# Per-batch first layer norm and bias add spread over the attention pipeline's opening slots, per-tile slot hand-over for dispatch, and expert groups of twelve blocks

A Trainium2 kernel in raw Bass, reviewed for correctness before it was run.

## The reference

~~~python
import numpy as np
import jax
import jax.numpy as jnp
def _softmax(x, axis=-1):
    return jax.nn.softmax(x, axis=axis)
def _gelu(x):
    return jax.nn.gelu(x, approximate=True)
def _silu(x):
    return jax.nn.silu(x)
def _sigmoid(x):
    return jax.nn.sigmoid(x)
def _layernorm(x, axis=-1, eps=1e-05):
    m = jnp.mean(x, axis=axis, keepdims=True)
    v = jnp.var(x, axis=axis, keepdims=True)
    return (x - m) / jnp.sqrt(v + eps)
def _scatter_add(tgt, idx, src, axis=0):
    return tgt.at[idx].add(src)
def _segment_sum(src, seg, n):
    return jax.ops.segment_sum(src, seg, n)
kernel_name = 'mk_seq_preln_d1_jaxref_r8_30298d'
def setup_inputs(seed: int=0):
    np.random.seed(seed)
    _w = jnp.asarray
    def _L0_attn_setup():
        import jax, jax.numpy as jnp
        import numpy as np
        D_MODEL = 128
        N_HEADS = 16
        D_HEAD = D_MODEL // N_HEADS
        B, L = (2, 256)
        key = jax.random.key(seed)
        ks = jax.random.split(key, 9)
        s = 1.0 / np.sqrt(D_MODEL)
        inp = {'x': jax.random.normal(ks[0], (B, L, D_MODEL), dtype=jnp.float32)}
        for i, name in enumerate(['wq', 'wk', 'wv', 'wo']):
            inp[name + '_w'] = jax.random.normal(ks[1 + 2 * i], (D_MODEL, D_MODEL), dtype=jnp.float32) * s
            inp[name + '_b'] = jax.random.normal(ks[2 + 2 * i], (D_MODEL,), dtype=jnp.float32) * 0.01
        return inp
    _L0_attn_in = _L0_attn_setup()
    def _L0_ffn_setup():
        import jax, jax.numpy as jnp
        import numpy as np
        NUM_EXPERTS = 8
        TOP_K = 2
        key = jax.random.key(seed)
        ks = jax.random.split(key, 6)
        B, S, D, H, E = (4, 128, 128, 256, NUM_EXPERTS)
        x = jax.random.normal(ks[0], (B, S, D), dtype=jnp.float32)
        Wg = jax.random.normal(ks[1], (D, E), dtype=jnp.float32) * 0.02
        W1 = jax.random.normal(ks[2], (E, D, H), dtype=jnp.float32) * 0.02
        b1 = jax.random.normal(ks[3], (E, H), dtype=jnp.float32) * 0.02
        W2 = jax.random.normal(ks[4], (E, H, D), dtype=jnp.float32) * 0.02
        b2 = jax.random.normal(ks[5], (E, D), dtype=jnp.float32) * 0.02
        return {'x': x, 'Wg': Wg, 'W1': W1, 'b1': b1, 'W2': W2, 'b2': b2}
    _L0_ffn_in = _L0_ffn_setup()
    _d = {'L0_attn_x': _L0_attn_in['x'], 'L0_attn_wq_w': _L0_attn_in['wq_w'], 'L0_attn_wq_b': _L0_attn_in['wq_b'], 'L0_attn_wk_w': _L0_attn_in['wk_w'], 'L0_attn_wk_b': _L0_attn_in['wk_b'], 'L0_attn_wv_w': _L0_attn_in['wv_w'], 'L0_attn_wv_b': _L0_attn_in['wv_b'], 'L0_attn_wo_w': _L0_attn_in['wo_w'], 'L0_attn_wo_b': _L0_attn_in['wo_b'], 'L0_ffn_Wg': _L0_ffn_in['Wg'], 'L0_ffn_W1': _L0_ffn_in['W1'], 'L0_ffn_b1': _L0_ffn_in['b1'], 'L0_ffn_W2': _L0_ffn_in['W2'], 'L0_ffn_b2': _L0_ffn_in['b2']}
    _x0 = _d['L0_attn_x']
    _d['L0_attn_x'] = jax.random.normal(jax.random.fold_in(jax.random.key(seed), 1), (8, 512, 128), dtype=_x0.dtype)
    del _x0
    return _d
def reference(L0_attn_x, L0_attn_wq_w, L0_attn_wq_b, L0_attn_wk_w, L0_attn_wk_b, L0_attn_wv_w, L0_attn_wv_b, L0_attn_wo_w, L0_attn_wo_b, L0_ffn_Wg, L0_ffn_W1, L0_ffn_b1, L0_ffn_W2, L0_ffn_b2):
    def _L0_attn_ref(x, wq_w, wq_b, wk_w, wk_b, wv_w, wv_b, wo_w, wo_b):
        import jax, jax.numpy as jnp
        import numpy as np
        D_MODEL = 128
        N_HEADS = 16
        D_HEAD = D_MODEL // N_HEADS
        B, L = (2, 256)
        b, l, d = x.shape
        h, dh = (N_HEADS, D_HEAD)
        def proj(w, bias):
            return (jnp.einsum('bld,ed->ble', x, w) + bias).reshape(b, l, h, dh).transpose(0, 2, 1, 3)
        Q, K, V = (proj(wq_w, wq_b), proj(wk_w, wk_b), proj(wv_w, wv_b))
        scores = jnp.einsum('bhld,bhsd->bhls', Q, K)
        causal = jnp.tril(jnp.ones((l, l), dtype=scores.dtype))
        out = jnp.einsum('bhls,bhsd->bhld', scores * causal, V)
        out = out.transpose(0, 2, 1, 3).reshape(b, l, d)
        return jnp.einsum('bld,ed->ble', out, wo_w) + wo_b
    def _L0_ffn_ref(x, Wg, W1, b1, W2, b2):
        import jax, jax.numpy as jnp
        import numpy as np
        NUM_EXPERTS = 8
        TOP_K = 2
        B, S, D = x.shape
        E, _, H = W1.shape
        OUT = W2.shape[2]
        xm = x.reshape(-1, D)
        logits = xm @ Wg
        probs = jax.nn.softmax(logits, axis=-1)
        topk_p, topk_i = jax.lax.top_k(probs, TOP_K)
        flat_e = topk_i.reshape(-1)
        flat_p = topk_p.reshape(-1)
        order = jnp.argsort(flat_e)
        tok_idx = order // TOP_K
        e_sorted = flat_e[order]
        p_sorted = flat_p[order]
        xs = xm[tok_idx]
        y = jnp.zeros((xs.shape[0], OUT), dtype=xs.dtype)
        for e in range(E):
            h = jax.nn.relu(xs @ W1[e] + b1[e])
            ye = h @ W2[e] + b2[e]
            m = (e_sorted == e)[:, None].astype(xs.dtype)
            y = y + m * ye
        y = y * p_sorted[:, None]
        out = jnp.zeros((B * S, OUT), dtype=y.dtype).at[tok_idx].add(y)
        return out.reshape(B, S, OUT)
    x = L0_attn_x
    x = x + _L0_attn_ref(_layernorm(x, axis=-1), L0_attn_wq_w, L0_attn_wq_b, L0_attn_wk_w, L0_attn_wk_b, L0_attn_wv_w, L0_attn_wv_b, L0_attn_wo_w, L0_attn_wo_b)
    x = x + _L0_ffn_ref(_layernorm(x, axis=-1), L0_ffn_Wg, L0_ffn_W1, L0_ffn_b1, L0_ffn_W2, L0_ffn_b2)
    return x
_drawn_inputs = setup_inputs
def setup_inputs(seed=0):
    import zlib
    import numpy as np
    out = dict(_drawn_inputs(seed))
    spreads = {}
    factors = {'L0_attn_wq_b': 5.877,
     'L0_attn_wk_b': 8.0,
     'L0_attn_wv_b': 8.0,
     'L0_attn_wo_b': 200.0,
     'L0_ffn_Wg': 21.42,
     'L0_ffn_W1': 24.238,
     'L0_ffn_b1': 178.831,
     'L0_ffn_W2': 8.0,
     'L0_ffn_b2': 200.0}
    for name, (base, spread) in spreads.items():
        noise = np.random.default_rng([zlib.crc32(name.encode()), seed]).standard_normal(out[name].shape)
        drawn = base * np.exp(spread * noise) if base else spread * noise
        out[name] = jnp.asarray(drawn.astype(out[name].dtype))
    for name, factor in factors.items():
        out[name] = (out[name] * factor).astype(out[name].dtype)
    return out
~~~

## The kernel before

This version passed the check below.

Parts that the change does not touch are left out, as marked.

~~~python
from contextlib import ExitStack
import concourse.bass as bass
from concourse import mybir
ALU = mybir.AluOpType
ACT = mybir.ActivationFunctionType
AX_X = mybir.AxisListType.X
F32 = mybir.dt.float32
BF16 = mybir.dt.bfloat16
I32 = mybir.dt.int32
U32 = mybir.dt.uint32
P = 128
HEADS = 16
DH = P // HEADS
EPS = 1e-5
def wait(eng, sem, value, most=None):
    if isinstance(value, int):
        value = value if most is None else min(value, most)
        if value <= 0:
            return
    eng.wait_ge(sem, value)
def run_slots(eng, stages, n_tiles, group, at_group=None):
    deepest = max(lag for lag, _ in stages)
    first = -(-deepest // group) * group + group
    for s in range(first):
        if at_group and s % group == 0:
            at_group(s // group)
        for lag, stage in stages:
            if s >= lag:
                stage((s - lag) // group, (s - lag) % group)
    with eng.Fori(first // group, n_tiles // group) as i:
        if at_group:
            at_group(i)
        for t in range(group):
            for lag, stage in stages:
                stage(i + (t - lag) // group, (t - lag) % group)
    for s in range(n_tiles, n_tiles + deepest):
        if at_group and s % group == 0:
            at_group(s // group)
        for lag, stage in stages:
            if s - lag < n_tiles:
                stage((s - lag) // group, (s - lag) % group)
def preln_linear_attention_moe(nc, x, w_qkv, b_qkv, b_q, w_o, b_o, w_gate, w1, b1, w2, b2, out):
    B, L, D = x.shape
    E, _, H = w1.shape
    T = L // P
    N = B * T
    TOKENS = N * P
    HC = H // P
    OUTER = D * DH
    K = 2
    ROW = D + 4
    REGION = TOKENS + P
    PAD_BLOCK = E * REGION
    NOWHERE = K * TOKENS
    G = 8
    HIDDEN, OUTPUT = 1, 3
    BLOCKS = -(-((K * TOKENS + E * (P - 1)) // P) // G) * G
    assert D == P and T == 4 and H == HC * P
    with ExitStack() as ctx:
        def sb(name, shape, dt=F32):
            return ctx.enter_context(nc.sbuf_tensor(name, shape, dt))
        def sem(name):
            return ctx.enter_context(nc.semaphore(name))
        dispatched = nc.dram_tensor("dispatched", [PAD_BLOCK + P, ROW], F32, kind="Internal").ap()
        returned = nc.dram_tensor("returned", [K * TOKENS, D], F32, kind="Internal").ap()
        ident = sb("ident", [P, P])
        causal = sb("causal", [P, P])
        earlier = sb("earlier", [P, P], BF16)
        ones = sb("ones", [P, P], BF16)
        headmask = sb("headmask", [P, P])
        eps = sb("eps", [P, 1])
        dest_in = sb("dest_in", [P, T, K])
        dest_from = sb("dest_from", [P, B])
        expert_no = sb("expert_no", [P, E])
        region_of = sb("region_of", [P, E])
        block_no = sb("block_no", [1, BLOCKS])
        block_row = sb("block_row", [1, BLOCKS])
        padding = sb("padding", [P, ROW])
        wqkv_sb = sb("wqkv_sb", [P, 3 * D])
        bqkv_bc = sb("bqkv_bc", [P, 3 * D])
        bq_col = sb("bq_col", [P, 1])
        wo_sb = sb("wo_sb", [P, D])
        bo_bc = sb("bo_bc", [P, D])
        wg_sb = sb("wg_sb", [P, E])
        w1_sb = sb("w1_sb", [P, E * H])
        b1_bc = sb("b1_bc", [P, E * H])
        w2_sb = sb("w2_sb", [P, HC, E * D])
        b2_bc = sb("b2_bc", [P, E * D])
        x_sb = sb("x_sb", [P, N * D])
        x2_sb = sb("x2_sb", [P, N * D])
        stats = sb("stats", [P, N, 6])
        mv = sb("mv", [P, N, 2])
        std = sb("std", [P, N])
        norm = sb("norm", [P, N * 2])
        back = sb("back", [P, N * K * D])
        chosen = sb("chosen", [P, N * K])
# ... lines 97 to 127 left out
        slot_f = sb("slot_f", [P, T, K])
        slot_next = sb("slot_next", [P, T * K], I32)
        slot = sb("slot", [P, T * K], I32)
        cnt_i = sb("cnt_i", [1, E], I32)
        end_row = sb("end_row", [1, E], I32)
# ... lines 133 to 148 left out
        ps = ctx.enter_context(nc.psum_tensor("ps", [P, 8, 512], F32))
# ... lines 150 to 164 left out
        consts, passed = sem("consts"), sem("passed")
        x_in = [sem(f"x_in{b}") for b in range(B)]
        w_att, w_ffn = sem("w_att"), sem("w_ffn")
        stats_raw, stats_done, std_done, rstd_done, norm_done = sem("stats_raw"), sem("stats_done"), sem("std_done"), sem("rstd_done"), sem("norm_done")
        xn_done, T1_done, xnT_done = sem("xn_done"), sem("T1_done"), sem("xnT_done")
        qkv_mm, qT_done, qkv_done = sem("qkv_mm"), sem("qT_done"), sem("qkv_done")
        outer_done, run_done, kv_done, state_done = sem("outer_done"), sem("run_done"), sem("kv_done"), sem("state_done")
        prod_done, o_done, oT_mm, oT_done = sem("prod_done"), sem("o_done"), sem("oT_mm"), sem("oT_done")
        att_mm, xb_done, x2_done = sem("att_mm"), sem("xb_done"), sem("x2_done")
        stats2_raw, stats2_done, std2_done, rstd2_done, norm2_done = (
            sem("stats2_raw"), sem("stats2_done"), sem("std2_done"), sem("rstd2_done"), sem("norm2_done"))
# ... lines 176 to 180 left out
        psum_done, before_done, before_h_done = sem("psum_done"), sem("before_done"), sem("before_h_done")
        place_done, placeof_done, slotf_done, slot_done = sem("place_done"), sem("placeof_done"), sem("slotf_done"), sem("slot_done")
        slots_taken = sem("slots_taken")
        dispatch_done = [sem(f"dispatch_done{t}") for t in range(T)]
        cnt_mm, table_step, end_row_done, table_done, pads_done = sem("cnt_mm"), sem("table_step"), sem("end_row_done"), sem("table_done"), sem("pads_done")
        xt_in = [sem(f"xt_in{t}") for t in range(G)]
        TX_done, xT_done, z_mm, z_done, TH_done, hT_done, y_mm, y_done = (
            sem("TX_done"), sem("xT_done"), sem("z_mm"), sem("z_done"), sem("TH_done"), sem("hT_done"), sem("y_mm"), sem("y_done"))
        dest_done = sem("dest_done")
        return_done = [sem(f"return_done{t}") for t in range(G)]
        back_in = [sem(f"back_in{b}") for b in range(B)]
        first_added, both_added = sem("first_added"), sem("both_added")
        stored = sem("stored")
        def tile(buf, b, t):
            return buf[:, bass.ds((T * b + t) * P, P)]
        def norm_at(buf, b, t, w):
            return buf[:, bass.ds((T * b + t) * 2 + w, 1)]
        def bcast(ap):
            return ap.partition_broadcast(P)
        x_t = x.rearrange("b (t p) d -> b p t d", p=P)
        out_t = out.rearrange("b (t p) d -> b p t d", p=P)
        back_t = returned.rearrange("(b t p k) d -> b p t (k d)", b=B, t=T, k=K)
        N_FILLS = 14
        N_CONSTS = N_FILLS + 11
        block = ctx.enter_context(nc.Block())
        def apart(eng):
            eng.sem_inc(passed, 1)
        def read(engine, numbers, most):
            return nc.values_load_multi_w_load_instructions(
                numbers, engines=[engine], min_val=0, max_val=most,
                skip_runtime_bounds_check_because="the table's steps bound them")[1]
        @block.sync
        def _(sp):
            def load_x(b):
                return sp.dma_start(x_sb[:, b * T * D:(b + 1) * T * D].rearrange("p (t d) -> p t d", t=T), x_t[b])
            for b in range(B):
                load_x(b).then_inc(x_in[b], 16)
            sp.dma_start(wqkv_sb[:, :], w_qkv).then_inc(w_att, 16)
            sp.dma_start(bqkv_bc[:, :], bcast(b_qkv)).then_inc(w_att, 16)
            sp.dma_start(bq_col[:, :], b_q).then_inc(w_att, 16)
            sp.dma_start(wo_sb[:, :], w_o).then_inc(w_att, 16)
            sp.dma_start(bo_bc[:, :], bcast(b_o)).then_inc(w_att, 16)
            sp.dma_start(wg_sb[:, :], w_gate).then_inc(w_att, 16)
            sp.dma_start(w1_sb[:, :].rearrange("d (e h) -> d e h", e=E), w1.rearrange("e d h -> d e h")).then_inc(w_ffn, 16)
            sp.dma_start(b1_bc[:, :], bcast(b1)).then_inc(w_ffn, 16)
            for c in range(HC):
                sp.dma_start(w2_sb[:, c, :].rearrange("p (e d) -> p e d", e=E),
                             w2[:, c * P:(c + 1) * P, :].rearrange("e p d -> p e d")).then_inc(w_ffn, 16)
            sp.dma_start(b2_bc[:, :], bcast(b2)).then_inc(w_ffn, 16)
            sp.wait_ge(consts, N_CONSTS)
            sp.dma_start(dispatched[PAD_BLOCK:PAD_BLOCK + P, :], padding[:, :]).then_inc(pads_done, 16)
            sp.wait_ge(end_row_done, 1)
            for row in read(mybir.EngineType.SP, end_row[0:1, 0:E], PAD_BLOCK):
                sp.dma_start(dispatched[bass.ds(row, P), :], padding[:, :]).then_inc(pads_done, 16)
            sp.wait_ge(table_done, 3)
            sp.wait_ge(pads_done, 16 * (E + 1))
            for t in range(T):
                sp.wait_ge(dispatch_done[t], 16 * B * K)
            def load_block(i, t, row):
                wait(sp, TX_done, G * (i - 1) + t + 1)
                apart(sp)
                wait(sp, return_done[t], 16 * i)
                apart(sp)
                sp.dma_start(xt[:, t, :], dispatched[bass.ds(row, P), :]).then_inc(xt_in[t], 16)
            rows_at = read(mybir.EngineType.SP, row_at[0:1, 0:G], PAD_BLOCK)
            for t in range(G):
                load_block(0, t, rows_at[t])
            with sp.Fori(1, BLOCKS // G) as i:
                rows_at = read(mybir.EngineType.SP, row_at[0:1, bass.ds(G * i, G)], PAD_BLOCK)
                for t in range(G):
                    load_block(i, t, rows_at[t])
            for t in range(G):
                sp.wait_ge(return_done[t], 16 * (BLOCKS // G))
            for b in range(B):
                sp.dma_start(back[:, b * T * K * D:(b + 1) * T * K * D].rearrange("p (t f) -> p t f", t=T),
                             back_t[b]).then_inc(back_in[b], 16)
            for b in range(B):
                sp.wait_ge(both_added, (b + 1) * T)
                sp.dma_start(out_t[b], x2_sb[:, b * T * D:(b + 1) * T * D].rearrange("p (t d) -> p t d", t=T)).then_inc(stored, 16)
            sp.wait_ge(stored, 16 * B)
        @block.gpsimd
        def _(pool):
# ... lines 263 to 266 left out
            pool.memset(headmask[:, :], 1.0).then_inc(consts, 1)
            pool.memset(eps[:, :], EPS).then_inc(consts, 1)
            pool.memset(padding[:, :], 0.0).then_inc(consts, 1)
            pool.memset(picked_before[:, :], 0.0).then_inc(consts, 1)
# ... lines 271 to 275 left out
                      allow_small_or_imprecise_dtypes=True).then_inc(consts, 1)
            pool.iota(dest_in[:, :, :], pattern=[[P * K, T], [1, K]], base=0, channel_multiplier=K,
                      allow_small_or_imprecise_dtypes=True).then_inc(consts, 1)
            pool.iota(dest_from[:, :], pattern=[[T * P * K, B]], base=0, channel_multiplier=0,
                      allow_small_or_imprecise_dtypes=True).then_inc(consts, 1)
            pool.memset(rows[:, :, :, :], 0.0).then_inc(consts, 1)
            pool.wait_ge(consts, N_FILLS)
            pool.affine_select(out=ident[:, :], in_=ident[:, :], compare_op=ALU.not_equal, fill=1.0,
                               base=0, pattern=[[-1, P]], channel_multiplier=1).then_inc(consts, 1)
            pool.affine_select(out=causal[:, :], in_=causal[:, :], compare_op=ALU.is_ge, fill=0.0,
                               base=0, pattern=[[1, P]], channel_multiplier=-1).then_inc(consts, 1)
            pool.affine_select(out=earlier[:, :], in_=earlier[:, :], compare_op=ALU.is_ge, fill=0.0,
                               base=-1, pattern=[[1, P]], channel_multiplier=-1).then_inc(consts, 1)
            hm = headmask[:, :].rearrange("p (h a) -> p h a", h=HEADS)
            pool.affine_select(out=hm, in_=hm, compare_op=ALU.is_ge, fill=0.0,
                               base=0, pattern=[[-DH, HEADS], [0, DH]], channel_multiplier=1).then_inc(consts, 1)
            pool.iota(padding[:, D:ROW].bitcast(I32), pattern=[[0, ROW - D]], base=NOWHERE, channel_multiplier=0).then_inc(consts, 1)
            pool.iota(block_row[:, :], pattern=[[P, BLOCKS]], base=0, channel_multiplier=0,
                      allow_small_or_imprecise_dtypes=True).then_inc(consts, 1)
            pool.memset(one_row[:, :], 1.0).then_inc(consts, 1)
            pool.memset(picked_before_h[:, :], 0.0).then_inc(consts, 1)
            pool.memset(w1_at[:, :], 0).then_inc(consts, 1)
            pool.memset(w2_at[:, :], 0).then_inc(consts, 1)
            pool.wait_ge(consts, N_FILLS + 10)
            pool.affine_select(out=hm, in_=hm, compare_op=ALU.is_ge, fill=0.0,
                               base=DH - 1, pattern=[[DH, HEADS], [0, DH]], channel_multiplier=-1).then_inc(consts, 1)
            def outer_product(b, t):
                g = T * b + t
                wait(pool, qkv_done, g + 1)
                wait(pool, run_done, g + 1 - T)
                k = qkv[:, t, D:2 * D].rearrange("p (h a) -> p h a", h=HEADS).unsqueeze(3).to_broadcast([P, HEADS, DH, DH])
                v = qkv[:, t, 2 * D:3 * D].rearrange("p (h b) -> p h b", h=HEADS).unsqueeze(2).to_broadcast([P, HEADS, DH, DH])
                pool.tensor_tensor(outer[:, t, :].rearrange("p (h a b) -> p h a b", h=HEADS, a=DH), k, v,
                                   ALU.mult).then_inc(outer_done, 1)
            def take_slots(b, t):
                if t:
                    return
                wait(pool, slot_done, b + 1)
                for u in range(T):
                    wait(pool, dispatch_done[u], 16 * K * b)
                apart(pool)
                pool.tensor_copy(slot[:, :], slot_next[:, :]).then_inc(slots_taken, 1)
            def dispatch(b, t):
                wait(pool, slots_taken, b + 1)
                wait(pool, rows_done, K * (T * b + t + 1))
                wait(pool, dest_done, T * b + t + 1)
                apart(pool)
                for k in range(K):
                    pool.indirect_dma_start(
                        out=dispatched[:, :], out_offset=bass.IndirectOffsetOnAxis(ap=slot[:, t * K + k:t * K + k + 1], axis=0),
                        in_=rows[:, t, k, :], in_offset=None).then_inc(dispatch_done[t], 16)
            pool.wait_ge(w_att, 6 * 16)
            pool.wait_ge(consts, N_CONSTS)
            for b in range(B):
                seq = slice(b * T * D, (b + 1) * T * D)
                pool.wait_ge(x_in[b], 16)
                pool.tensor_tensor(x2_sb[:, seq].rearrange("p (t d) -> p t d", t=T), x_sb[:, seq].rearrange("p (t d) -> p t d", t=T),
                                   bo_bc[:, :].unsqueeze(1).to_broadcast([P, T, D]), ALU.add).then_inc(xb_done, 1)
            run_slots(pool, [(0, outer_product), (13, take_slots), (13, dispatch)], N, T)
            def send_back(i, t):
                wait(pool, y_done, G * i + t + 1)
                apart(pool)
                pool.indirect_dma_start(
                    out=returned[:, :], out_offset=bass.IndirectOffsetOnAxis(ap=xt[:, t, D:D + 1].bitcast(I32), axis=0),
                    in_=y_sb[:, t, :], in_offset=None,
                    bounds_check=K * TOKENS - 1, oob_is_err=False).then_inc(return_done[t], 16)
            with pool.Fori(0, BLOCKS // G) as i:
                for t in range(G):
                    send_back(i, t)
        @block.scalar
        def _(act):
            def normalize(b, t):
                g = T * b + t
                wait(act, T1_done, g + 1 - T)
                act.activation(xn[:, t, :], tile(x_sb, b, t), ACT.Identity, bias=norm_at(norm, b, t, 1),
                               scale=norm_at(norm, b, t, 0)).then_inc(xn_done, 1)
            def xnT_out(b, t):
                wait(act, T1_done, T * b + t + 1)
                wait(act, qkv_mm, T * b + t + 1 - T)
                act.activation(xnT[:, t, :], ps_T1, ACT.Identity).then_inc(xnT_done, 1)
            def qT_out(b, t):
                wait(act, qkv_mm, T * b + t + 1)
                wait(act, oT_mm, T * b + t + 1 - T)
                act.activation(qT[:, t, :], ps_qT, ACT.Identity, bias=bq_col[:, 0:1]).then_inc(qT_done, 1)
            def oT_out(b, t):
                wait(act, oT_mm, T * b + t + 1)
                wait(act, att_mm, T * b + t + 1 - T)
                act.activation(oT[:, t, :], ps_oT, ACT.Identity).then_inc(oT_done, 1)
            def deviation2(b, t):
                wait(act, stats2_done, T * b + t + 1)
                wait(act, rstd2_done, T * b + t + 1 - T)
                act.activation(std2[:, t:t + 1], mv2[:, t, 1:2], ACT.Sqrt, bias=eps[:, 0:1]).then_inc(std2_done, 1)
            def normalize2(b, t):
                wait(act, norm2_done, T * b + t + 1)
                wait(act, x2_done, T * b + t + 1)
                wait(act, T2_done, T * b + t + 1 - T)
                act.activation(xn2[:, t, :], tile(x2_sb, b, t), ACT.Identity, bias=norm_at(norm2, b, t, 1),
                               scale=norm_at(norm2, b, t, 0)).then_inc(xn2_done, 1)
            def rows_out(b, t):
                wait(act, dispatch_done[t], 16 * K * b)
                for k in range(K):
                    act.activation(rows[:, t, k, 0:D], tile(x2_sb, b, t), ACT.Identity, bias=norm_at(norm2, b, t, 1),
                                   scale=norm_at(norm2, b, t, 0)).then_inc(rows_done, 1)
            def xn2T_out(b, t):
                wait(act, T2_done, T * b + t + 1)
                wait(act, lg_mm, T * b + t + 1 - T)
                act.activation(xn2T[:, t, :], ps_T2, ACT.Identity).then_inc(xn2T_done, 1)
            def exponentials(b, t):
                if t == T - 1:
                    wait(act, shift_done, b + 1)
                    wait(act, topi_done, T * b)
                    wait(act, gsum_done, b)
                    act.activation(expd[:, :, :], shifted[:, :, :], ACT.Exp).then_inc(exp_done, 1)
            act.wait_ge(consts, N_CONSTS)
            act.wait_ge(stats_done, N)
            act.activation(std[:, :], mv[:, :, 1], ACT.Sqrt, bias=eps[:, 0:1]).then_inc(std_done, 1)
            act.wait_ge(norm_done, 1)
            act.wait_ge(w_att, 6 * 16)
            run_slots(act, [(11, exponentials), (9, normalize2), (2, qT_out), (1, xnT_out), (14, rows_out), (9, xn2T_out),
                            (7, deviation2), (0, normalize), (5, oT_out)], N, T)
            def xT_out(i, t):
                n = G * i + t
                wait(act, TX_done, n + 1)
                wait(act, z_mm, n + 1 - G)
                act.activation(xT[:, t, :], ps_x[t % 2], ACT.Identity).then_inc(xT_done, 1)
            def hT_out(i, t):
                n = G * i + t
                wait(act, TH_done, n + 1)
                wait(act, y_mm, n + 1 - G)
                act.activation(hT[:, t, :, :].rearrange("p c k -> p (c k)"), ps_h[t % 2], ACT.Relu).then_inc(hT_done, 1)
            run_slots(act, [(0, xT_out), (2, hT_out)], BLOCKS, G)
        @block.vector
        def _(dve):
            def qkv_out(b, t):
                g = T * b + t
                wait(dve, qkv_mm, g + 1)
                wait(dve, outer_done, g + 1 - T)
                wait(dve, kv_done, (T - 1) * b)
                dve.tensor_tensor(qkv[:, t, :], ps_qkv, bqkv_bc[:, :], ALU.add).then_inc(qkv_done, 1)
            def state_out(b, t):
                if t == 0:
                    return
                wait(dve, kv_done, (T - 1) * b + t)
                wait(dve, att_mm, T * b + t - 2)
                wait(dve, oT_mm, T * b + t + 1 - T)
                dve.tensor_tensor(state[:, t, :], ps_state, headmask[:, :], ALU.mult).then_inc(state_done, 1)
            def attend(b, t):
                g = T * b + t
                wait(dve, run_done, g + 1)
                wait(dve, o_done, g - 1)
                q = qkv[:, t, 0:D].rearrange("p (h a) -> p h a", h=HEADS).unsqueeze(3).to_broadcast([P, HEADS, DH, DH])
                run = ps_run[t % 2].rearrange("p u f -> p (u f)").rearrange("p (h a b) -> p h a b", h=HEADS, a=DH)
                dve.tensor_tensor(prod[:, t % 2, :].rearrange("p (h a b) -> p h a b", h=HEADS, a=DH), run, q,
                                  ALU.mult).then_inc(prod_done, 1)
            def attend_sum(b, t):
                g = T * b + t
                wait(dve, prod_done, g + 1)
                wait(dve, oT_mm, g + 1 - T)
                dve.tensor_reduce(o_sb[:, t, :].rearrange("p (h b) -> p h b", h=HEADS),
                                  prod[:, t % 2, :].rearrange("p (h a b) -> p h b a", h=HEADS, a=DH),
                                  AX_X, ALU.add).then_inc(o_done, 1)
            def add_residual(b, t):
                g = T * b + t
                wait(dve, att_mm, g + 1)
                dve.tensor_tensor(tile(x2_sb, b, t), ps_att, tile(x2_sb, b, t), ALU.add).then_inc(x2_done, 1)
            def stats2_out(b, t):
                g = T * b + t
                wait(dve, x2_done, g + 1)
                apart(dve)
                dve.bn_stats(stats2[:, t, :], tile(x2_sb, b, t)).then_inc(stats2_raw, 1)
            def mean2_out(b, t):
                g = T * b + t
                wait(dve, stats2_raw, g + 1)
                wait(dve, std2_done, g + 1 - T)
                apart(dve)
                dve.bn_aggr(mv2[:, t, :], stats2[:, t, :]).then_inc(stats2_done, 1)
            def scale2_out(b, t):
                g = T * b + t
                wait(dve, std2_done, g + 1)
                dve.reciprocal(norm_at(norm2, b, t, 0), std2[:, t:t + 1]).then_inc(rstd2_done, 1)
            def shift2_out(b, t):
                g = T * b + t
                wait(dve, rstd2_done, g + 1)
                dve.scalar_tensor_tensor(out=norm_at(norm2, b, t, 1), in0=mv2[:, t, 0:1], scalar=-1.0,
                                         in1=norm_at(norm2, b, t, 0), op0=ALU.mult, op1=ALU.mult).then_inc(norm2_done, 1)
            def destinations(b, t):
                wait(dve, dispatch_done[t], 16 * K * b)
                dve.tensor_scalar(rows[:, t, :, D:D + 1].bitcast(I32), dest_in[:, t, :].unsqueeze(2), dest_from[:, bass.ds(b, 1)], None,
                                  ALU.add).then_inc(dest_done, 1)
            def over_e(ap):
                return ap[:, :].unsqueeze(2).to_broadcast([P, T, E])
            def softmax_start(b, t):
                if t < T - 1:
                    return
                wait(dve, lg_mm, T * (b + 1))
                wait(dve, att_mm, T * b + t + 5, N)
                dve.tensor_reduce(gmax[:, :], ps_lg, AX_X, ALU.max).then_inc(gmax_done, 1)
                wait(dve, gmax_done, b + 1)
                dve.tensor_tensor(shifted[:, :, :], ps_lg, over_e(gmax), ALU.subtract).then_inc(shift_done, 1)
            def softmax_end(b, t):
                if t < T - 1:
                    return
                wait(dve, exp_done, b + 1)
                dve.tensor_reduce(gsum[:, :], expd[:, :, :], AX_X, ALU.add).then_inc(gsum_done, 1)
                for u in range(T):
                    dve.max(top[:, u, :], expd[:, u, :]).then_inc(top_done, 1)
                wait(dve, gsum_done, b + 1)
                dve.reciprocal(grec[:, :], gsum[:, :]).then_inc(grec_done, 1)
                for u in range(T):
                    wait(dve, top_done, T * b + u + 1)
                    apart(dve)
                    dve.max_index(top_i[:, u, :], top[:, u, :], expd[:, u, :]).then_inc(topi_done, 1)
                wait(dve, grec_done, b + 1)
                dve.tensor_tensor(chosen[:, bass.ds(T * b * K, T * K)].rearrange("p (t k) -> p t k", t=T), top[:, :, 0:K],
                                  grec[:, :].unsqueeze(2).to_broadcast([P, T, K]), ALU.mult).then_inc(chosen_done, 1)
                wait(dve, topi_done, T * (b + 1))
                dve.tensor_copy(top_f[:, :, :], top_i[:, :, 0:K]).then_inc(topf_done, 1)
            def count(b, t):
                if t < T - 1:
                    return
                wait(dve, topf_done, b + 1)
                dve.tensor_tensor(pick[:, :, :, :], top_f[:, :, :].unsqueeze(3).to_broadcast([P, T, K, E]),
                                  expert_no[:, :].unsqueeze(1).unsqueeze(1).to_broadcast([P, T, K, E]),
                                  ALU.is_equal).then_inc(pick_done, 1)
                wait(dve, pick_done, b + 1)
                wait(dve, place_mm, b)
                dve.tensor_tensor(picked[:, :, :], pick[:, :, 0, :], pick[:, :, 1, :], ALU.add).then_inc(picked_done, 1)
            def places(b, t):
                if t < T - 1:
                    return
                wait(dve, place_mm, b + 1)
                wait(dve, lg_mm, T * b + t + 3, N)
                wait(dve, att_mm, T * b + t + 7, N)
                dve.tensor_tensor(place[:, :, :], ps_place, region_of[:, :].unsqueeze(1).to_broadcast([P, T, E]),
                                  ALU.add).then_inc(place_done, 1)
                dve.tensor_reduce(picked_sum[:, :], picked[:, :, :].rearrange("p t e -> p e t"), AX_X, ALU.add).then_inc(psum_done, 1)
                wait(dve, place_done, b + 1)
                dve.tensor_tensor(place_of[:, :, :, :], pick[:, :, :, :], place[:, :, :].unsqueeze(2).to_broadcast([P, T, K, E]),
                                  ALU.mult).then_inc(placeof_done, 1)
                wait(dve, psum_done, b + 1)
                dve.tensor_tensor(picked_before[:, :], picked_before[:, :], picked_sum[:, :], ALU.add).then_inc(before_done, 1)
                wait(dve, placeof_done, b + 1)
                dve.tensor_reduce(slot_f[:, :, :], place_of[:, :, :, :], AX_X, ALU.add).then_inc(slotf_done, 1)
                wait(dve, before_done, b + 1)
                dve.tensor_copy(picked_before_h[:, :], picked_before[:, :]).then_inc(before_h_done, 1)
                wait(dve, slotf_done, b + 1)
                wait(dve, slots_taken, b)
                dve.tensor_copy(slot_next[:, :].rearrange("p (t k) -> p t k", t=T), slot_f[:, :, :]).then_inc(slot_done, 1)
            for b in range(B):
                dve.wait_ge(x_in[b], 16)
                for g in range(b * T, (b + 1) * T):
                    dve.bn_stats(stats[:, g, :], x_sb[:, g * D:(g + 1) * D]).then_inc(stats_raw, 1)
                for g in range(b * T, (b + 1) * T):
                    dve.wait_ge(stats_raw, g + 1)
                    dve.bn_aggr(mv[:, g, :], stats[:, g, :]).then_inc(stats_done, 1)
            dve.wait_ge(std_done, 1)
            norm_v = norm[:, :].rearrange("p (g w) -> p g w", w=2)
            dve.reciprocal(norm_v[:, :, 0], std[:, :]).then_inc(rstd_done, 1)
            dve.wait_ge(rstd_done, 1)
            dve.scalar_tensor_tensor(out=norm_v[:, :, 1], in0=mv[:, :, 0], scalar=-1.0, in1=norm_v[:, :, 0],
                                     op0=ALU.mult, op1=ALU.mult).then_inc(norm_done, 1)
            dve.wait_ge(w_att, 6 * 16)
            dve.wait_ge(consts, N_CONSTS)
            dve.wait_ge(xb_done, B)
            run_slots(dve, [(6, scale2_out), (3, attend_sum), (0, qkv_out), (1, state_out), (10, places), (8, softmax_start),
                            (4, add_residual), (6, shift2_out), (9, softmax_end), (9, count), (11, destinations),
                            (4, stats2_out), (2, attend), (4, mean2_out)], N, T)
            steps = 0
            def step(ins):
                nonlocal steps
                steps += 1
                ins.then_inc(table_step, 1)
                dve.wait_ge(table_step, steps)
            dve.wait_ge(cnt_mm, 1)
            dve.tensor_tensor(end_row[:, :], ps_cnt, region_of[0:1, :], ALU.add).then_inc(end_row_done, 1)
            step(dve.tensor_scalar(cnt_i[:, :], ps_cnt, float(P - 1), None, ALU.add))
            step(dve.tensor_scalar(cnt_i[:, :], cnt_i[:, :], P.bit_length() - 1, None, ALU.arith_shift_right))
            step(dve.tensor_copy(n_blocks[:, :], cnt_i[:, :]))
            step(dve.tensor_tensor_scan(end_block[:, :], one_row[:, :], n_blocks[:, :], 0.0, ALU.mult, ALU.add))
            dve.tensor_tensor(past[:, :, :], block_no[:, :].unsqueeze(2).to_broadcast([1, BLOCKS, E]),
                              end_block[:, :].unsqueeze(1).to_broadcast([1, BLOCKS, E]), ALU.is_ge).then_inc(table_step, 1)
            dve.tensor_scalar(jump[:, :], n_blocks[:, :], -float(P), float(REGION), ALU.mult, ALU.add).then_inc(table_step, 1)
            steps += 1
            dve.wait_ge(table_step, steps)
            dve.tensor_reduce(expert_f[:, :], past[:, :, :], AX_X, ALU.add).then_inc(table_step, 1)
            steps += 1
            dve.wait_ge(table_step, steps)
            dve.tensor_tensor(skipped[:, :, :], past[:, :, :], jump[:, :].unsqueeze(1).to_broadcast([1, BLOCKS, E]),
                              ALU.mult).then_inc(table_step, 1)
            steps += 1
            dve.wait_ge(table_step, steps)
            dve.tensor_scalar(w1_at[:, HIDDEN:HIDDEN + BLOCKS], expert_f[:, :], float(E - 1), float(H), ALU.min, ALU.mult).then_inc(table_done, 1)
            dve.tensor_scalar(w2_at[:, OUTPUT:OUTPUT + BLOCKS], expert_f[:, :], float(E - 1), float(D), ALU.min, ALU.mult).then_inc(table_done, 1)
            steps += 1
            dve.wait_ge(table_step, steps)
            step(dve.tensor_reduce(row_f[:, :], skipped[:, :, :], AX_X, ALU.add))
            step(dve.tensor_tensor(row_f[:, :], row_f[:, :], block_row[:, :], ALU.add))
            dve.tensor_scalar(row_at[:, :], row_f[:, :], float(PAD_BLOCK), None, ALU.min).then_inc(table_done, 1)
            dve.wait_ge(table_done, 2)
            dve.wait_ge(w_ffn, (3 + HC) * 16)
            at = {}
            def experts_of_group(i):
# ... lines 578 to 584 left out
            def y_out(i, t):
# ... lines 586 to 588 left out
                dve.tensor_tensor(y_sb[:, t, :], ps_y[t % 2], b2_bc[:, bass.ds(at[OUTPUT][(t + OUTPUT) % G], D)], ALU.add).then_inc(y_done, 1)
            run_slots(dve, [(HIDDEN, z_out), (OUTPUT, y_out)], BLOCKS, G, experts_of_group)
            for b in range(B):
                dve.wait_ge(back_in[b], 16)
                for k in range(K):
                    for t in range(T):
# ... lines 595 to 598 left out
                        dve.scalar_tensor_tensor(out=dst, in0=back[:, (g * K + k) * D:(g * K + k + 1) * D],
                                                 scalar=chosen[:, g * K + k:g * K + k + 1], in1=dst,
                                                 op0=ALU.mult, op1=ALU.add).then_inc(both_added if k else first_added, 1)
        @block.tensor
        def _(pe):
# ... lines 604 to 623 left out
            def sum_state(b, t):
                if t == 0:
                    return
                wait(pe, qkv_done, T * b + t)
                wait(pe, state_done, (T - 1) * b + t - 1)
# ... lines 629 to 663 left out
            def rank(b, t):
                if t < T - 1:
                    return
                wait(pe, picked_done, b + 1)
                wait(pe, x2_done, T * b + t + 6, N)
# ... lines 669 to 678 left out
            pe.wait_ge(w_att, 6 * 16)
            run_slots(pe, [(1, project), (0, transpose1), (2, sum_state), (9, gate), (11, rank), (5, project_out),
                           (8, transpose2), (3, running_sums), (4, o_transposed)], N, T)
            pe.wait_ge(before_h_done, B)
# ... lines 683 to 706 left out
            def output(i, t):
# ... lines 708 to 712 left out
                mm.then_inc(y_mm, 1)
            run_slots(pe, [(0, transpose_x), (HIDDEN, hidden), (2, transpose_h), (OUTPUT, output)], BLOCKS, G, experts_of_group)
_OUT = (8, 512, 128)
def kernel(L0_attn_x, L0_attn_wq_w, L0_attn_wq_b, L0_attn_wk_w, L0_attn_wk_b, L0_attn_wv_w, L0_attn_wv_b,
# ... lines 717 to 735 left out
    args = {name: nc.dram_tensor(name, a.shape, mybir.dt.from_np(a.dtype), kind="ExternalInput").ap()
            for name, a in arrays.items()}
    out = nc.dram_tensor("out", _OUT, F32, kind="ExternalOutput").ap()
    preln_linear_attention_moe(nc, out=out, **args)
    result = run_bass_kernel_spmd(nc, [arrays], core_ids=[0])
    return result.results[0]["out"]
~~~

## The change

The change shortens the start-up of the fused attention and mixture-of-experts kernel. Only the first batch of `x` is loaded ahead of the attention weights. The first layer norm and the `bo` pre-add run batch by batch through a new `at_slot` hook in the unrolled opening slots, instead of for all batches up front. Dispatch slots are copied per tile, so one tile no longer waits for the whole previous batch. The expert phase runs in groups of 12 blocks instead of 8, giving deeper buffering and fewer loop trips.

~~~diff
--- before.py
+++ after.py
@@ -17,17 +17,19 @@
         value = value if most is None else min(value, most)
         if value <= 0:
             return
     eng.wait_ge(sem, value)
-def run_slots(eng, stages, n_tiles, group, at_group=None):
+def run_slots(eng, stages, n_tiles, group, at_group=None, at_slot=None):
     deepest = max(lag for lag, _ in stages)
     first = -(-deepest // group) * group + group
     for s in range(first):
         if at_group and s % group == 0:
             at_group(s // group)
         for lag, stage in stages:
             if s >= lag:
                 stage((s - lag) // group, (s - lag) % group)
+        if at_slot:
+            at_slot(s)
     with eng.Fori(first // group, n_tiles // group) as i:
         if at_group:
             at_group(i)
         for t in range(group):
@@ -51,9 +53,9 @@
     ROW = D + 4
     REGION = TOKENS + P
     PAD_BLOCK = E * REGION
     NOWHERE = K * TOKENS
-    G = 8
+    G = 12
     HIDDEN, OUTPUT = 1, 3
     BLOCKS = -(-((K * TOKENS + E * (P - 1)) // P) // G) * G
     assert D == P and T == 4 and H == HC * P
     with ExitStack() as ctx:
@@ -212,16 +214,17 @@
         @block.sync
         def _(sp):
             def load_x(b):
                 return sp.dma_start(x_sb[:, b * T * D:(b + 1) * T * D].rearrange("p (t d) -> p t d", t=T), x_t[b])
-            for b in range(B):
-                load_x(b).then_inc(x_in[b], 16)
+            load_x(0).then_inc(x_in[0], 16)
             sp.dma_start(wqkv_sb[:, :], w_qkv).then_inc(w_att, 16)
             sp.dma_start(bqkv_bc[:, :], bcast(b_qkv)).then_inc(w_att, 16)
             sp.dma_start(bq_col[:, :], b_q).then_inc(w_att, 16)
             sp.dma_start(wo_sb[:, :], w_o).then_inc(w_att, 16)
             sp.dma_start(bo_bc[:, :], bcast(b_o)).then_inc(w_att, 16)
             sp.dma_start(wg_sb[:, :], w_gate).then_inc(w_att, 16)
+            for b in range(1, B):
+                load_x(b).then_inc(x_in[b], 16)
             sp.dma_start(w1_sb[:, :].rearrange("d (e h) -> d e h", e=E), w1.rearrange("e d h -> d e h")).then_inc(w_ffn, 16)
             sp.dma_start(b1_bc[:, :], bcast(b1)).then_inc(w_ffn, 16)
             for c in range(HC):
                 sp.dma_start(w2_sb[:, c, :].rearrange("p (e d) -> p e d", e=E),
@@ -307,17 +310,14 @@
                 v = qkv[:, t, 2 * D:3 * D].rearrange("p (h b) -> p h b", h=HEADS).unsqueeze(2).to_broadcast([P, HEADS, DH, DH])
                 pool.tensor_tensor(outer[:, t, :].rearrange("p (h a b) -> p h a b", h=HEADS, a=DH), k, v,
                                    ALU.mult).then_inc(outer_done, 1)
             def take_slots(b, t):
-                if t:
-                    return
                 wait(pool, slot_done, b + 1)
-                for u in range(T):
-                    wait(pool, dispatch_done[u], 16 * K * b)
+                wait(pool, dispatch_done[t], 16 * K * b)
                 apart(pool)
-                pool.tensor_copy(slot[:, :], slot_next[:, :]).then_inc(slots_taken, 1)
+                pool.tensor_copy(slot[:, t * K:(t + 1) * K], slot_next[:, t * K:(t + 1) * K]).then_inc(slots_taken, 1)
             def dispatch(b, t):
-                wait(pool, slots_taken, b + 1)
+                wait(pool, slots_taken, T * b + t + 1)
                 wait(pool, rows_done, K * (T * b + t + 1))
                 wait(pool, dest_done, T * b + t + 1)
                 apart(pool)
                 for k in range(K):
@@ -325,14 +325,16 @@
                         out=dispatched[:, :], out_offset=bass.IndirectOffsetOnAxis(ap=slot[:, t * K + k:t * K + k + 1], axis=0),
                         in_=rows[:, t, k, :], in_offset=None).then_inc(dispatch_done[t], 16)
             pool.wait_ge(w_att, 6 * 16)
             pool.wait_ge(consts, N_CONSTS)
-            for b in range(B):
+            def add_bias(b):
+                if b >= B:
+                    return
                 seq = slice(b * T * D, (b + 1) * T * D)
                 pool.wait_ge(x_in[b], 16)
                 pool.tensor_tensor(x2_sb[:, seq].rearrange("p (t d) -> p t d", t=T), x_sb[:, seq].rearrange("p (t d) -> p t d", t=T),
                                    bo_bc[:, :].unsqueeze(1).to_broadcast([P, T, D]), ALU.add).then_inc(xb_done, 1)
-            run_slots(pool, [(0, outer_product), (13, take_slots), (13, dispatch)], N, T)
+            run_slots(pool, [(0, outer_product), (13, take_slots), (13, dispatch)], N, T, at_slot=add_bias)
             def send_back(i, t):
                 wait(pool, y_done, G * i + t + 1)
                 apart(pool)
                 pool.indirect_dma_start(
@@ -345,8 +347,9 @@
         @block.scalar
         def _(act):
             def normalize(b, t):
                 g = T * b + t
+                wait(act, norm_done, b + 1)
                 wait(act, T1_done, g + 1 - T)
                 act.activation(xn[:, t, :], tile(x_sb, b, t), ACT.Identity, bias=norm_at(norm, b, t, 1),
                                scale=norm_at(norm, b, t, 0)).then_inc(xn_done, 1)
             def xnT_out(b, t):
@@ -386,14 +389,16 @@
                     wait(act, topi_done, T * b)
                     wait(act, gsum_done, b)
                     act.activation(expd[:, :, :], shifted[:, :, :], ACT.Exp).then_inc(exp_done, 1)
             act.wait_ge(consts, N_CONSTS)
-            act.wait_ge(stats_done, N)
-            act.activation(std[:, :], mv[:, :, 1], ACT.Sqrt, bias=eps[:, 0:1]).then_inc(std_done, 1)
-            act.wait_ge(norm_done, 1)
+            def deviation1(b):
+                if b < B:
+                    act.wait_ge(stats_done, T * (b + 1))
+                    act.activation(std[:, b * T:(b + 1) * T], mv[:, b * T:(b + 1) * T, 1], ACT.Sqrt, bias=eps[:, 0:1]).then_inc(std_done, 1)
+            deviation1(0)
             act.wait_ge(w_att, 6 * 16)
             run_slots(act, [(11, exponentials), (9, normalize2), (2, qT_out), (1, xnT_out), (14, rows_out), (9, xn2T_out),
-                            (7, deviation2), (0, normalize), (5, oT_out)], N, T)
+                            (7, deviation2), (0, normalize), (5, oT_out)], N, T, at_slot=lambda s: deviation1(s) if s else None)
             def xT_out(i, t):
                 n = G * i + t
                 wait(act, TX_done, n + 1)
                 wait(act, z_mm, n + 1 - G)
@@ -436,8 +441,9 @@
                                   AX_X, ALU.add).then_inc(o_done, 1)
             def add_residual(b, t):
                 g = T * b + t
                 wait(dve, att_mm, g + 1)
+                wait(dve, xb_done, b + 1)
                 dve.tensor_tensor(tile(x2_sb, b, t), ps_att, tile(x2_sb, b, t), ALU.add).then_inc(x2_done, 1)
             def stats2_out(b, t):
                 g = T * b + t
                 wait(dve, x2_done, g + 1)
@@ -518,29 +524,37 @@
                 dve.tensor_reduce(slot_f[:, :, :], place_of[:, :, :, :], AX_X, ALU.add).then_inc(slotf_done, 1)
                 wait(dve, before_done, b + 1)
                 dve.tensor_copy(picked_before_h[:, :], picked_before[:, :]).then_inc(before_h_done, 1)
                 wait(dve, slotf_done, b + 1)
-                wait(dve, slots_taken, b)
+                wait(dve, slots_taken, T * b)
                 dve.tensor_copy(slot_next[:, :].rearrange("p (t k) -> p t k", t=T), slot_f[:, :, :]).then_inc(slot_done, 1)
-            for b in range(B):
+            def mean1_out(b):
                 dve.wait_ge(x_in[b], 16)
                 for g in range(b * T, (b + 1) * T):
                     dve.bn_stats(stats[:, g, :], x_sb[:, g * D:(g + 1) * D]).then_inc(stats_raw, 1)
                 for g in range(b * T, (b + 1) * T):
                     dve.wait_ge(stats_raw, g + 1)
                     dve.bn_aggr(mv[:, g, :], stats[:, g, :]).then_inc(stats_done, 1)
-            dve.wait_ge(std_done, 1)
-            norm_v = norm[:, :].rearrange("p (g w) -> p g w", w=2)
-            dve.reciprocal(norm_v[:, :, 0], std[:, :]).then_inc(rstd_done, 1)
-            dve.wait_ge(rstd_done, 1)
-            dve.scalar_tensor_tensor(out=norm_v[:, :, 1], in0=mv[:, :, 0], scalar=-1.0, in1=norm_v[:, :, 0],
-                                     op0=ALU.mult, op1=ALU.mult).then_inc(norm_done, 1)
+            def scale1_out(b):
+                norm_v = norm[:, b * T * 2:(b + 1) * T * 2].rearrange("p (g w) -> p g w", w=2)
+                dve.wait_ge(std_done, b + 1)
+                dve.reciprocal(norm_v[:, :, 0], std[:, b * T:(b + 1) * T]).then_inc(rstd_done, 1)
+                dve.wait_ge(rstd_done, b + 1)
+                dve.scalar_tensor_tensor(out=norm_v[:, :, 1], in0=mv[:, b * T:(b + 1) * T, 0], scalar=-1.0, in1=norm_v[:, :, 0],
+                                         op0=ALU.mult, op1=ALU.mult).then_inc(norm_done, 1)
+            def normalize_ahead(s):
+                if 0 < s < B:
+                    scale1_out(s)
+                if s + 2 < B:
+                    mean1_out(s + 2)
+            mean1_out(0)
+            scale1_out(0)
+            mean1_out(1)
             dve.wait_ge(w_att, 6 * 16)
             dve.wait_ge(consts, N_CONSTS)
-            dve.wait_ge(xb_done, B)
             run_slots(dve, [(6, scale2_out), (3, attend_sum), (0, qkv_out), (1, state_out), (10, places), (8, softmax_start),
                             (4, add_residual), (6, shift2_out), (9, softmax_end), (9, count), (11, destinations),
-                            (4, stats2_out), (2, attend), (4, mean2_out)], N, T)
+                            (4, stats2_out), (2, attend), (4, mean2_out)], N, T, at_slot=normalize_ahead)
             steps = 0
             def step(ins):
                 nonlocal steps
                 steps += 1
~~~

## The check

The check is the build for the chip, then a run in the instruction-level simulator with its race detector on. The run must end, and the outputs must be finite and agree with the reference within bounds. The ways it can end:

A. it passes
B. a data race: two accesses to the same memory (SBUF, PSUM or DRAM) that nothing orders, a PSUM bank conflict among them
C. a semaphore race: a wait that different increments can meet, or an increment or clear that is not ordered with a wait and can change what the wait sees
D. deadlock or hang: instructions wait on each other for ever, whether the build finds the cycle, the simulator stops, or the run times out
E. NaN or inf turns up in an output or on the way
F. wrong values: finite, but they differ from the reference by more than the check allows
G. a read of memory that was never written or still holds another tile's data, or an access out of bounds
H. the build refuses the kernel: no space, an operand or instruction that the hardware rules do not allow, or a check of the builder such as low-precision accumulation
I. the chip stops the program with an error

## The review, before the run

Sizes: B=8, T=4, N=32, K=2, E=8.

**Group size.** (8192+1016)//128 = 71, which rounds up to 72 for G=8 and for G=12. `BLOCKS` stays 72, with 6 groups. The visible users scale with G: `return_done[t]` ends at 16·6, and `TX_done` waits for `G * (i - 1) + t + 1`. The bank choice `t % 2` stays continuous because 12 is even. `(t + OUTPUT) % G` still gives the slot's index in its group. Expert `run_slots` on PE and DVE has `first` = 24, loop groups 2 to 5, and tail slots 72 to 74. The tail calls `at_group(6)`, which presumably reads `w1_at` entries 72 to 83. That needs a table of at least `BLOCKS + G` entries, and its declaration is not shown. The memset over the whole table suggests it is padded.

**Space.** The five expert buffers (`xt`, `xT`, z, `hT`, `y_sb`) take about 3600 B per block and partition, so 43.2 KB at G=12. The rest comes to about 164 KB: 33 KB weights and biases, 33 KB `x_sb` plus `x2_sb`, 33 KB `back`, about 51 KB attention buffers, and small tables. The total is about 207 KB against about 208 KiB (the Trainium skill, SBUF page). It fits narrowly. Semaphores grow by 8 to roughly 120 of the 256 on the core, of which some are reserved. Expert offsets held in registers probably grow from 16 to 24 on PE and DVE. The limit is not visible.

**First norm.** `mean1_out(b)` waits for `x_in[b]`, and `stats_done` reaches 4(b+1). `deviation1(b)` waits for exactly that. `scale1_out(b)` waits for `std_done` b+1, which also orders its read of `mv` after `bn_aggr`. `normalize` waits for `norm_done` b+1, so its `x_sb` read is ordered through DVE's `x_in` wait. Column ranges of `mv`, `std` and `norm` are disjoint between batches. ACT and Pool have 20 opening slots and DVE has 16, so every hook call has a static batch number and all eight batches are served.

**Cycle check on the norm.**
- DVE's end of slot s waits for ACT's end of slot s.
- ACT there needs `mean1_out(s)`, from DVE's end of slot s−2, or before the slots for s=1.
- DVE slot s−2 may need PE and ACT slot s−1, through `attend` and `scale2_out`, which still precedes ACT's end of slot s.
- `normalize` in ACT slot 4b needs DVE slot b. Batch 0 is finished before the slots begin.

No cycle.

**Bias pre-add.** `add_bias(b)` runs at the end of Pool slot b. `add_residual` first touches batch b in DVE slot 4b+4 and now has `wait(dve, xb_done, b + 1)`, which replaces the removed wait for all B. Only Pool increments `xb_done`.

**Slot hand-over.** `take_slots(b,t)` waits for `slot_done` b+1 and for `dispatch_done[t]` at 32·b, so the DMAs that read those two columns have finished. `dispatch` waits for `T * b + t + 1`. DVE rewrites `slot_next` after `slots_taken` ≥ 4b, meaning all four copies of batch b−1. Other tiles' DMAs read other columns of `slot`.

**Tightest new edge.** This is the place that most needed a deadlock trace. `places(b)` in DVE slot 4b+13 now waits for Pool slot 4b+12, where it used to wait for 4b+9. Pool must first finish `dispatch(b-1,2)` in slot 4b+11. That needs `rows_out` in ACT slot 4b+12 and `destinations` in DVE slot 4b+9. It must also finish `outer_product(4b+12)`, which needs `qkv_out` in DVE slot 4b+12 and `run_done` from PE slot 4b+11. The ACT slot needs PE through slot 4b+11 and earlier DVE slots. `rows_out(b-1,2)` itself waits only for batch b−2's dispatch. Nothing reaches back to DVE slot 4b+13. The last batch follows the same order in the tail.

**Other points.** Moving the `x` loads changes no count: `w_att` still totals 96, and each `x_in[b]` has its own semaphore. PSUM accesses and their ordering waits are unchanged. Arithmetic is the same, split by batch. Multiplying by 12 in a loop expression is no new kind of operation, since `(T - 1) * b` was already used.

Least trust: `G = 12`, for SBUF room, register room and the unseen table width.

A 80%, B 4%, C 2%, D 5%, E 0.5%, F 1.5%, G 1.5%, H 5%, I 0.5%.

Forecast: A.

## The result

The version passed the check.

## An earlier try

An earlier version of this change deadlocked:

~~~text
DeadlockException: Deadlock detected!
simulate(): machine quiescent with 47 timeline(s) still parked — deadlock:
  core 0 I-1065: parked on SemWait { wait: SyncWait { sync_type: semaphore, id: 113, ant_name: Some("stats_done"), wait_mode: sem_ge_imm, wait_value: Some(12), wait_reg: None }, receive_overhead_ns: 8 }
  core 0 I-1067: parked on DeviceAcquire { device: Engine { engine: Activation, component: WAIT_STAGE }, role: OTHER, parts: DeviceParts { mask: 65535, mode: 0 } }
  core 0 I-1069: parked on DeviceAcquire { device: Engine { engine: Activation, component: WAIT_STAGE }, role: OTHER, parts: DeviceParts { mask: 65535, mode: 0 } }
  core 0 I-1071: parked on DeviceAcquire { device: Engine { engine: Activation, component: WAIT_STAGE }, role: OTHER, parts: DeviceParts { mask: 65535, mode: 0 } }
  core 0 I-1073: parked on DeviceAcquire { device: Engine { engine: Activation, component: WAIT_STAGE }, role: OTHER, parts: DeviceParts { mask: 65535, mode: 0 } }
  core 0 I-1075: parked on DeviceAcquire { device: Engine { engine: Activation, component: WAIT_STAGE }, role: OTHER, parts: DeviceParts { mask: 65535, mode: 0 } }
[cut]
~~~

From that version to this one:

~~~diff
--- before.py
+++ after.py
@@ -389,22 +389,21 @@
                     wait(act, topi_done, T * b)
                     wait(act, gsum_done, b)
                     act.activation(expd[:, :, :], shifted[:, :, :], ACT.Exp).then_inc(exp_done, 1)
             act.wait_ge(consts, N_CONSTS)
             def deviation1(b):
                 if b < B:
                     act.wait_ge(stats_done, T * (b + 1))
                     act.activation(std[:, b * T:(b + 1) * T], mv[:, b * T:(b + 1) * T, 1], ACT.Sqrt, bias=eps[:, 0:1]).then_inc(std_done, 1)
             deviation1(0)
-            deviation1(1)
             act.wait_ge(w_att, 6 * 16)
             run_slots(act, [(11, exponentials), (9, normalize2), (2, qT_out), (1, xnT_out), (14, rows_out), (9, xn2T_out),
-                            (7, deviation2), (0, normalize), (5, oT_out)], N, T, at_slot=lambda s: deviation1(s + 2))
+                            (7, deviation2), (0, normalize), (5, oT_out)], N, T, at_slot=lambda s: deviation1(s) if s else None)
             def xT_out(i, t):
                 n = G * i + t
                 wait(act, TX_done, n + 1)
                 wait(act, z_mm, n + 1 - G)
                 act.activation(xT[:, t, :], ps_x[t % 2], ACT.Identity).then_inc(xT_done, 1)
             def hT_out(i, t):
                 n = G * i + t
                 wait(act, TH_done, n + 1)
                 wait(act, y_mm, n + 1 - G)
@@ -541,21 +540,21 @@
                 dve.reciprocal(norm_v[:, :, 0], std[:, b * T:(b + 1) * T]).then_inc(rstd_done, 1)
                 dve.wait_ge(rstd_done, b + 1)
                 dve.scalar_tensor_tensor(out=norm_v[:, :, 1], in0=mv[:, b * T:(b + 1) * T, 0], scalar=-1.0, in1=norm_v[:, :, 0],
                                          op0=ALU.mult, op1=ALU.mult).then_inc(norm_done, 1)
             def normalize_ahead(s):
                 if 0 < s < B:
                     scale1_out(s)
                 if s + 2 < B:
                     mean1_out(s + 2)
-            for b in range(2):
-                mean1_out(b)
+            mean1_out(0)
             scale1_out(0)
+            mean1_out(1)
             dve.wait_ge(w_att, 6 * 16)
             dve.wait_ge(consts, N_CONSTS)
             run_slots(dve, [(6, scale2_out), (3, attend_sum), (0, qkv_out), (1, state_out), (10, places), (8, softmax_start),
                             (4, add_residual), (6, shift2_out), (9, softmax_end), (9, count), (11, destinations),
                             (4, stats2_out), (2, attend), (4, mean2_out)], N, T, at_slot=normalize_ahead)
             steps = 0
             def step(ins):
                 nonlocal steps
                 steps += 1
~~~

## Which parts matter

Each of these was run through the same check:

- the change without its part at lines 224 to 319 (from `sp.dma_start(w1_sb[:, :].rearrange("d (e h) -> d e h", e=E), w1.rearra`) of the kernel before: deadlocked ("DeadlockException: Deadlock detected! / simulate(): machine quiescent with 32 timeline(s) still parked — deadlock: /   core 0 I-1004: parked on SemWait { wait: SyncWait { sync_type: semaphore, id: 113, ant_name: Some("stats_done"), wait_mode: sem_ge_imm, wait_value: Some(8), wait_reg: None }, receive_overhead_ns: 8 }")
- the change without its part at lines 349 to 395 (from `wait(act, T1_done, g + 1 - T)`) of the kernel before: deadlocked ("DeadlockException: Deadlock detected! / simulate(): machine quiescent with 36 timeline(s) still parked — deadlock: /   core 0 I-1058: parked on SemWait { wait: SyncWait { sync_type: semaphore, id: 113, ant_name: Some("stats_done"), wait_mode: sem_ge_imm, wait_value: Some(32), wait_reg: None }, receive_overhead_ns: 8 }")
- the change without its part at lines 440 to 542 (from `dve.tensor_tensor(tile(x2_sb, b, t), ps_att, tile(x2_sb, b, t), ALU.ad`) of the kernel before: read memory that it had not written, or went out of bounds ("RuntimeError: Attempt to read data for sbuf tensor std (id: 33) accessed memory that's partially uninitialized")

## Why

The riskiest place is the first layer norm, now spread over two engines' opening slots. An earlier try deadlocked there.

**The earlier cycle.** ACT's hook was `deviation1(s + 2)`, so at the end of ACT slot 0 it waited for `stats_done` ≥ 4·3 = 12, the value in the report.
- The increments from 9 to 12 come from `mean1_out(2)`, at the end of DVE slot 0, after `qkv_out(0,0)`.
- `qkv_out(0,0)` waits for `qkv_mm` ≥ 1. That comes from `project`, which has lag 1, so it runs in PE slot 1.
- `xnT_out(0,0)` also has lag 1, so it sits in ACT slot 1, behind the parked hook. The body of `project` is left out above; that it needs `xnT` is read from the names and from `xnT_out`'s wait on `qkv_mm`.

**Why the present order holds.** ACT's end of slot s now needs `mean1_out(s)`.
- For s ≥ 2 this is at the end of DVE slot s−2. `qkv_out` there needs PE slot s−1, hence `xnT_out` in ACT slot s−1, which is already past.
- For s = 1 `mean1_out(1)` stands before the DVE slots.
- `scale1_out(s-2)`, in the same DVE hook for s ≥ 3, needs `deviation1(s-2)`, at the end of ACT slot s−2, also past.

The DVE prelude was reordered in the same edit. By code order the ACT shift is what breaks the cycle, but no run separates the two.

**Both sides must move together.**
- With the old ACT side, ACT waits for `stats_done` ≥ 32 before its first `Sqrt`. DVE has given 4 and stands in `scale1_out(0)`, waiting for `std_done`. That run deadlocked on 32.
- With the old DVE side, `std_done` = 1 covers only four columns of `std`, while the old `reciprocal` reads all 32. That run read `std` partly unwritten.
- Without the part at lines 224 to 319, only `load_x(0)` is left. `mean1_out(1)` waits on `x_in[1]` for ever, `stats_done` stays at 4, and `deviation1(1)` parks on 8. That part also holds Pool's slot hand-over, but the run stopped before testing it.

**Bias pre-add.** `add_bias(b)` ends Pool slot b. `add_residual` reaches batch b in DVE slot 4b+4 and has `wait(dve, xb_done, b + 1)`. For batch 0 the add is issued after `outer_product(0,0)`, so `outer_done` ≥ 1 does not cover it; the wait on `xb_done` orders it directly. Dropping that wait alone was not run.

**Slot hand-over.** `slots_taken` now rises four times a batch, and both waits were rescaled: `T * b + t + 1` in `dispatch` and `T * b` in `places`. Leaving `b` in `places` would make batch 1's rewrite of `slot_next` wait for one copy of four (not run). `take_slots(b,t)` waits for `dispatch_done[t]` ≥ 32·b, which is two DMAs of 16 per batch, so its two columns are free. `places(b)` in DVE slot 4b+13 needs Pool slot 4b+12, which needs `qkv_out` in DVE slot 4b+12 and `rows_out` in ACT slot 4b+12. `qkv_out` there reaches on to PE and ACT slot 4b+13 through `project` and `xnT_out`, but by the printed code neither needs anything from DVE slot 4b+13.

**Groups of twelve.** `BLOCKS` is 72 either way, now six groups of twelve. 12 is even, so `t % 2` still alternates across group borders; an odd group would put two neighbouring blocks on one buffer (not run). The pass settles that SBUF, registers and table width suffice. It does not show by how much.

No run isolates `G`, the bias wait or the slot hand-over. Their soundness rests on the counts above and on the pass as a whole.

## On a chip

The pass shows no chip time, so the shorter start-up the change aims at is open; nothing shown measures it. The `Sqrt` for `std` is a fitted table on the chip with a loose error budget (the Trainium skill, ScalarE: Activation LUTs), and nothing shown tells whether the simulator models that error.

## The review in hindsight

The forecast was right. The deciding step was the cycle check on the norm: "ACT there needs `mean1_out(s)`, from DVE's end of slot s−2, or before the slots for s=1", followed by the bound that DVE slot s−2 reaches only to ACT slot s−1. That is the distance that separates this version from the one that deadlocked.

One real flaw lies in the support for that bound: "through `attend` and `scale2_out`". Those stages have lags 2 and 6, and `if s >= lag` keeps them out of DVE slots 0 and 1. There the binding stage is `qkv_out`, at lag 0 against `project` and `xnT_out` at lag 1. It gives the same bound, and it is the stage that closed the earlier cycle.

The review also gave least trust to `G = 12`. The failing runs shown all stopped around the split norm or the loads that feed it, and none singles out the group size.

## What to carry to other kernels

When work done up front is moved into per-slot hooks on two engines, place each hook in its engine's code order and follow the waits of every stage in front of it, the smallest-lag stage first. A stage at lag 0 that consumes a result made at lag 1 already ties one engine's slot s to another's slot s+1, so a hook that waits too far ahead can close a cycle, as `deviation1(s + 2)` did. When one whole-array step becomes one step per batch, change producer and consumer together: the runs with one side left old ended in a deadlock and in a read of unwritten `std`.
